# A change to a kernel

A Trainium2 kernel in raw Bass. Each change is traced through the code before it is run; then its result is given, and at the end why.

## The inputs

The reference program's inputs, by name, type and shape:

~~~text
L0_attn_a_hidden_states: float32 [4, 1024, 128]
L0_attn_a_attention_mask: int32 [4, 256]
L0_attn_a_ln_attn_g: float32 [128]
L0_attn_a_ln_attn_b: float32 [128]
L0_attn_a_Wq: float32 [128, 128]
L0_attn_a_bq: float32 [128]
L0_attn_a_Wk: float32 [128, 128]
L0_attn_a_bk: float32 [128]
L0_attn_a_Wv: float32 [128, 128]
L0_attn_a_bv: float32 [128]
L0_attn_a_ln_conv_g: float32 [128]
L0_attn_a_ln_conv_b: float32 [128]
L0_attn_a_conv_w: float32 [128, 32, 4]
L0_attn_a_conv_b: float32 [128]
L0_attn_a_ln_boom_g: float32 [128]
L0_attn_a_ln_boom_b: float32 [128]
L0_attn_a_Wb: float32 [512, 128]
L0_attn_a_bb: float32 [512]
L0_attn_a_Wu: float32 [128, 512]
L0_attn_a_bu: float32 [128]
L0_attn_b_w_in: float32 [384, 128]
L0_attn_b_w_out: float32 [128, 128]
L0_ffn_Wg: float32 [8, 128, 512]
L0_ffn_Wu: float32 [8, 128, 512]
L0_ffn_Wd: float32 [8, 512, 128]
~~~

## The kernel

This version passes the check below. Parts that the changes do not touch are left out, as marked.

~~~python
from contextlib import ExitStack
import concourse.bass as bass
import numpy as np
from concourse import mybir
F32 = mybir.dt.float32
F32R = mybir.dt.float32r
BF16 = mybir.dt.bfloat16
I32 = mybir.dt.int32
BF16_NP = mybir.dt.np(BF16)
ALU = mybir.AluOpType
ACT = mybir.ActivationFunctionType
AX = mybir.AxisListType
P = 128
D = 128
B, S = 4, 1024
TOK = B * S
NT = 512
TILES = TOK // NT
SUB = NT // P
BLK = S // P
# ... lines 21 to 27 left out
HG = 4
NG = HEADS // HG
UNITS = B * NG
PARTS = 3
# ... lines 32 to 35 left out
K2 = K1 + PARTS
HALF = P // 2
MROWS = HG * SUB
SCALE = float(np.float32(1.0) / np.sqrt(np.float32(HD)))
SLOTS = 3
PR = 3
STEPS = [(c, j) for c in (1, 0) for j in range(SUB * c + SUB)]
WIDTH = [(c + 1) * NT - max(c * NT, j * P) for c, j in STEPS]
def in_turns(w):
    return [(0, 1)] if 2 * w <= NT else [(0,), (1,)]
TURNS = [(st, hps) for st in range(len(STEPS)) for hps in in_turns(WIDTH[st])]
NG_S = len(TURNS)
TURNS_TO = [sum(1 for st, _ in TURNS if st <= last) for last in range(len(STEPS))]
MASKED = [st for st, (c, j) in enumerate(STEPS) if j >= c * SUB]
FIRST_OF_C = {1: 0, 0: TURNS_TO[2 * SUB - 1]}
JOBS = ([(1, i, 1, hps) for i in range(SUB, 2 * SUB) for hps in in_turns((i - SUB + 1) * P)]
        + [(1, i, 0, hps) for i in range(SUB, 2 * SUB) for hps in in_turns(NT)]
        + [(0, i, 0, hps) for i in range(SUB) for hps in in_turns((i + 1) * P)])
JOB_WIDTH = [NT if c > kc else (i % SUB + 1) * P for c, i, kc, _ in JOBS]
# ... lines 55 to 60 stand in the diff
STORED = 16 * 8
NEG = -1e30
AT = {"tok": (0, 1), "T1": (2, 4), "copy": (2, 4), "conv": (5, 6), "a1": (6, 7), "T5": (7, 8),
      "stats5": (8, 9), "norm5": (11, 13), "T7": (12, 14), "h2": (12, 14),
      "q": (15, 18), "k": (16, 21), "v": (17, 20),
# ... lines 66 to 77 left out
T_Q, T_K, T_V, T_BOOM, T_DOWN, T_CONV, T_IN, T_OUT = 0, 1, 2, 3, 7, 11, 15, 18
T_COUNT = 19
def build(nc, ap):
    x_in, out = ap["hidden"], ap["out"]
    with ExitStack() as ctx:
        def sb(name, shape, dt=F32, stack=ctx):
            return stack.enter_context(nc.sbuf_tensor(name, shape, dt))
        def sem(name):
            return ctx.enter_context(nc.semaphore(name))
# ... lines 87 to 91 left out
        ident = sb("ident", [P, P])
        later = sb("later", [P, 3, P + HALF], BF16)
# ... lines 94 to 102 left out
        st = sb("st", [P, SUB, 6])
        mv = sb("mv", [P, SUB, 2])
        lnw = sb("lnw", [P, 2, SUB])
        ntok = sb("ntok", [P, NT])
        ps = ctx.enter_context(nc.psum_tensor("ps", [P, 8, NT], F32))
        stp = sb("stp", [P, SUB, 6])
        mvp = sb("mvp", [P, SUB, 2])
# ... lines 110 to 117 stand in the diff
            prow = sb("prow", [PAR_ROWS, P], F32, one)
            wraw = sb("wraw", [P, 15 * P], F32, one)
            convx = sb("convx", [P, TAPS, P], F32, one)
        with ExitStack() as one:
            q2, k2 = (sb(n, [P, 2, S], BF16, one) for n in ("qs2", "ks2"))
            v_tok = sb("v_tok", [P, BLK, D], F32, one)
            rl = sb("rl", [P, SUB, HG], F32, one)
# ... lines 125 to 148 left out
        with ExitStack() as two:
            q0, k0 = (sb(n, [P, 2, S], BF16, two) for n in ("qs0", "ks0"))
            q1, k1 = (sb(n, [P, 2, S], BF16, two) for n in ("qs1", "ks1"))
            with ExitStack() as gg:
                qkp = sb("qkp", [P, RING, 2, PARTS, NT], BF16, gg)
# ... lines 154 to 158 left out
            vp = sb("vp", [P, 2, BLK, HG, 32], F32, two)
            ctxt = sb("ctxt", [P, BLK, D], F32, two)
            ctxT = sb("ctxT", [P, NT], F32, two)
            pr = sb("pr", [P, PR, HG, NT], F32, two)
# ... lines 163 to 165 left out
        md = nc.dram_tensor("md", (4, PARTS, MROWS, P), BF16, kind="Internal").ap()
        names = """x_loaded x_rest_loaded small_loaded zeros pool_setup conv_loaded
# ... lines 168 to 170 left out
            a_n5 a_T7 a_h2 a_q a_k a_v a_cumq a_meanq a_kq a_cumk a_meank a_vq a_a2 a_T9 a_st9 a_mv9
            a_n9 a_T10 a_h3 a_up a_hid0 a_hid1 a_gel a_dn a_y a_T13 a_x1 stored""".split()
        s = {n: sem(n) for n in names}
        FF_NAMES = "st mv rs norm xT xhi xlo gate up silu prod hhi hlo dn y_done y_out yT xadd".split()
        FS = [{n: sem(f"ff{layer}_{n}") for n in FF_NAMES} for layer in range(2)]
# ... lines 176 to 183 stand in the diff
            return ps[:, n, :]
        def xs(blk, n=1):
            return x[:, bass.ds(blk * P + NT, n * P)]
        def col(r):
# ... lines 188 to 213 left out
        def store_qkv(sp, t):
            done, tok = G[f"stored{t % RING}"], slice(t * NT, (t + 1) * NT)
# ... lines 216 to 218 left out
            for m, (i, rows) in [(0, (0, slice(0, 3))), (0, (1, slice(3, 5))), (0, (2, slice(5, 6))),
# ... lines 220 to 222 left out
                sp.dma_start(qkd[m].rearrange("r f t -> f r t")[:, rows, tok],
                             qkp[:, t % RING, m, i, :].unsqueeze(1).to_broadcast([P, copies, NT])).then_inc(done, 16)
            sp.wait_ge(G["vcopy"], t + 1)
            sp.dma_start(vd.rearrange("(n p) d -> p n d", p=P)[:, t * SUB:(t + 1) * SUB, :],
                         v_out[:, t % RING, :].rearrange("p (n d) -> p n d", d=D)).then_inc(done, 16)
        def wait_stored(engine):
# ... lines 229 to 236 stand in the diff
            for half in range(2):
                r = half * HALF
                q.dma_start(qs[n % SLOTS][r + K1:r + K2, :, c * NT:(c + 1) * NT], rows[half]
                            ).then_inc(T[f"m_loaded{c}"], 16)
        def attention_loads(sp):
            def load_unit(n):
                b, g, slot = n // NG, n % NG, n % SLOTS
                for c in (1, 0):
                    tok, at = slice(b * S + c * NT, b * S + (c + 1) * NT), slice(c * NT, (c + 1) * NT)
                    got = T[f"loaded{slot}{c}"]
                    for e in range(2):
                        r, hs = e * HALF, slice(g * HG + 2 * e, g * HG + 2 * e + 2)
                        for m, dst in ((0, qs[slot]), (1, ks[slot])):
                            sp.dma_start(dst[r:r + QK_ROWS, :, at],
                                         qkd[m].rearrange("r (d h) t -> (r d) h t", h=HEADS)[:, hs, tok]).then_inc(got, 16)
                        sp.dma_start(qs[slot][r + QK_ROWS:r + K1, :, at], ap["al_q"][:, hs, at]).then_inc(got, 16)
                        sp.dma_start(ks[slot][r + QK_ROWS:r + K2, :, at], ap["al_k"][:, hs, at]).then_inc(got, 16)
# ... lines 254 to 256 left out
            sp.dma_start(later[:], ap["later"]).then_inc(T["later_loaded"], 16)
            for t in range(TILES):
                if t == TILES - 1:
                    sp.wait_ge(FS[0]["xadd"], TILES + 1)
# ... lines 261 to 270 left out
            for n in range(UNITS):
                if n and n + 2 < UNITS:
                    sp.wait_ge(T["scores"], n * NG_S)
                    load_unit(n + 2)
                if n % NG == NG - 2 and n // NG + 1 < B:
                    sp.wait_ge(T["vp"], n + 2)
# ... lines 277 to 279 left out
                if n + 1 < UNITS:
                    maxima_out(sp, n * 2 + 2)
                    maxima_in(sp, n * 2 + 2, n + 1, 1)
        def w_in_blocks(dst):
            for m, src in enumerate((bank(3)[:, 3 * P:4 * P], bank(4)[:, 0:P], bank(4)[:, P:2 * P])):
                to = dst[:, m * D:(m + 1) * D]
# ... lines 286 to 294 stand in the diff
            return buf[:, :, 0:len(hps) * w].rearrange("p e (a w) -> p e a w", w=w)
        def part(t, m, i):
            return qkp[:, t % RING, m, i, :]
        @block.sync
        def _(sp):
# ... lines 300 to 311 left out
            with sp.Fori(0, TILES) as t:
                sp.wait_ge(FS[1]["xadd"], t + 2)
# ... lines 314 to 317 left out
        def _(pool):
            g = nc.gpsimd
            steps = [0]
            def setup(ins):
                steps[0] += 1
                ins.then_inc(s["pool_setup"], 1)
                pool.wait_ge(s["pool_setup"], steps[0])
# ... lines 325 to 330 stand in the diff
            setup(g.memset(hT[:, 0:TAPS - 1], 0.0))
            setup(g.memset(convx[:], 0.0))
            pool.wait_ge(s["conv_loaded"], 16)
            for gr in range(CONV_GROUPS):
                r = slice(gr * GW, (gr + 1) * GW)
                setup(g.tensor_copy(convx[r, :, gr * GW:(gr + 1) * GW],
                                    convraw[r, :].rearrange("o (i k) -> o k i", k=TAPS)))
            assert steps[0] == SETUP_MATRICES
            def late_setup():
                setup(g.iota(rinv[:].bitcast(I32), pattern=[[1, S]], base=1, channel_multiplier=0))
            def norms_of_input(lo, hi):
                pool.wait_ge(s["a_mvx"], hi)
                done = [10 if lo else 0]
                def link(ins):
                    done[0] += 1
                    ins.then_inc(s["a_lnx"], 1)
                    pool.wait_ge(s["a_lnx"], done[0])
# ... lines 348 to 351 left out
                link(g.tensor_tensor(tmp[0], var, e, ALU.add))
                link(g.tensor_tensor(L[L_RSTD], tmp[0], h, ALU.pow))
                link(g.tensor_tensor(tmp[1], L[L_RSTD], L[L_RSTD], ALU.mult))
                link(g.tensor_tensor(tmp[2], tmp[1], var, ALU.mult))
                link(g.tensor_tensor(tmp[3], tmp[2], e, ALU.add))
                link(g.tensor_tensor(tmp[0], tmp[3], h, ALU.pow))
                link(g.tensor_tensor(L[L_BOTH], tmp[0], L[L_RSTD], ALU.mult))
                link(g.tensor_tensor(tmp[1], mean, L[L_BOTH], ALU.mult))
                link(g.tensor_tensor(L[L_BOTH_BIAS], z, tmp[1], ALU.subtract))
                link(g.tensor_tensor(L[L_MEAN], mean, z, ALU.add))
            def inner_norm(base, got, n_got, u):
                sl, one = slice(u * SUB, (u + 1) * SUB), slice(0, SUB)
                pool.wait_ge(got, n_got)
                done = [0]
                def link(ins):
                    done[0] += 1
                    ins.then_inc(s["a_pool"], 1)
                    pool.wait_ge(s["a_pool"], base + done[0])
                link(g.tensor_tensor(lna[:, 0, sl], mva[:, sl, 1], eps[:, one], ALU.add))
                link(g.tensor_tensor(lna[:, 1, sl], lna[:, 0, sl], half[:, one], ALU.pow))
                link(g.tensor_tensor(lna[:, 2, sl], mva[:, sl, 0], lna[:, 1, sl], ALU.mult))
                link(g.tensor_tensor(lna[:, 3, sl], zeros[:, one], lna[:, 2, sl], ALU.subtract))
# ... lines 374 to 391 left out
            for p in range(2 * CH):
# ... lines 393 to 395 left out
                if p in SPLIT_AT[:3]:
                    r = SPLIT_AT.index(p)
                    pool.wait_ge(s["split_hi"], r * 3 + 3)
                    for m in range(3):
                        g.tensor_tensor(w_lo[m][:, r * S:(r + 1) * S], raw[r % 2][m][:],
                                        w_hi[m][:, r * S:(r + 1) * S].bitcast(F32),
                                        ALU.subtract).then_inc(s["split_lo"], 1)
# ... lines 403 to 407 left out
            def project_step(t, r):
# ... lines 409 to 411 left out
                if r == 8:
                    for m in range(2):
                        pool.wait_ge(G["second"], t * 2 + m + 1)
                        g.tensor_tensor(part(t, m, 2), qkr[:, t % 2, m, :], part(t, m, 1),
                                        ALU.subtract).then_inc(G["third"], 1)
# ... lines 417 to 420 left out
            def ffn_beside_sequences(f):
# ... lines 422 to 429 left out
                            norm(i * 2 + (p // CH + 1))
                for p in range(2 * CH):
                    if p == NORM_AT[0]:
                        norm(TILES - 1)
# ... lines 434 to 456 stand in the diff
            def transpose4(dst, src):
                for j in range(SUB):
                    mm = pe.transpose(dst[:, j * P:(j + 1) * P], src[:, j * P:(j + 1) * P], ident[:])
                return mm
# ... lines 461 to 531 left out
            pe.wait_ge(s["pool_setup"], SETUP_MATRICES)
            for p in range(AT["T1"][0] + 1):
                sequence_step(0, p, first=True)
            pe.wait_ge(s["pool_setup"], SETUP_MATRICES)
            pe.wait_ge(s["small_loaded"], 16 * N_SMALL)
            for t in range(T_COUNT):
                if T_CONV <= t < T_IN:
                    src = convx[:, t - T_CONV, :]
                else:
                    r = t if t < T_CONV else t - TAPS
                    src = wraw[:, r * P:(r + 1) * P]
                mm = pe.transpose(bank(t // 4)[:, (t % 4) * P:(t % 4 + 1) * P], src, ident[:])
            mm.then_inc(s["wraw_T"], 1)
            pe.transpose(bank(7)[:, 0:PAR_ROWS], prow[:, :], ident[0:PAR_ROWS, 0:PAR_ROWS]).then_inc(s["par_T"], 1)
# ... lines 546 to 573 left out
            def ffn(f, sequences):
# ... lines 575 to 588 left out
                def pair(i, last):
                    for h in range(2):
                        t = i * 2 + h
                        end = last and h == 1
                        for c in range(CH):
# ... lines 594 to 598 left out
                            if c == NORM_AT[h] + 4 and not end:
                                pe.wait_ge(f["xadd"], t + 1)
# ... lines 601 to 626 left out
                if not sequences:
                    pe.wait_ge(f["xadd"], TILES + 1)
            def attention():
                def hide_later(dst, tables):
                    for at, n in enumerate(tables):
                        for e in range(2):
                            r = slice(e * HALF, (e + 1) * HALF)
                            mm = pe.matmul(dst[e][:, at * HALF:(at + 1) * HALF], later[r, n, 0:P],
                                           later[r, n, P:P + HALF], start=False, stop=n == tables[-1])
                    return mm
                def take_max(k, slot, buf):
                    c, i, kc, hps = JOBS[k]
                    w, diag = JOB_WIDTH[k], c == kc
                    for a, hp in enumerate(hps):
                        dst = [buf[:, e, a * w:(a + 1) * w] for e in range(2)]
                        for e in range(2):
                            r = slice(e * HALF, e * HALF + K1)
                            mm = pe.matmul(dst[e], qs[slot][r, hp, i * P:(i + 1) * P],
                                           ks[slot][r, hp, kc * NT:kc * NT + w], start=True, stop=not diag)
# ... lines 646 to 658 stand in the diff
                            r = slice(e * HALF, e * HALF + K2)
                            mm = pe.matmul(dst[e], ks[slot][r, hp, j * P:(j + 1) * P], qs[slot][r, hp, q0:q0 + w],
                                           start=True, stop=st not in MASKED)
                        if st in MASKED:
                            mm = hide_later([d[:, 0:HALF] for d in dst], (2,))
                    mm.then_inc(T["scores"], 1)
                def weigh(n, st):
                    c, j = STEPS[st]
                    q0 = max(c * NT, j * P) - c * NT
                    pe.wait_ge(T["exp"], n * NG_S + TURNS_TO[st])
                    if st in MASKED:
                        pe.wait_ge(T["masked"], n * len(MASKED) + MASKED.index(st) + 1)
                    if j == 0 and n * 2 + 1 - c > 0:
                        pe.wait_ge(T["o_out"], n * 2 + 1 - c)
                    for h in range(HG):
                        mm = pe.matmul(ps[32 * h:32 * h + 32, 6, q0:NT], vp[:, n % 2, j, h, :],
                                       pr[:, st % PR, h, 0:NT - q0], start=(j == 0),
                                       stop=(j == SUB * c + SUB - 1))
                    if j == SUB * c + SUB - 1:
                        mm.then_inc(T["pv"], 1)
                def result_T(n, c):
                    pe.wait_ge(T["o_out"], n * 2 + 2 - c)
                    transpose4(bank(7), ntok).then_inc(T["oT"], 1)
                def context_T(b, u):
                    pe.wait_ge(T["ctx"], b * (2 * NG) + 2 * NG)
                    if u == 1:
                        pe.wait_ge(T["xadd"], b * 2 + 1)
                    transpose4(bank(7), ctxt[:, u * SUB:(u + 1) * SUB, :].rearrange("p j d -> p (j d)")
                               ).then_inc(T["cT"], 1)
                def project_out(b, u):
                    pe.wait_ge(T["c_out"], b * 2 + u + 1)
                    for j in range(SUB):
# ... lines 691 to 749 stand in the diff
                        transpose4(bank(7), ntok).then_inc(FS[1]["xT"], 1)
                pe.wait_ge(T["later_loaded"], 16)
                k = 0
                for r in range(PROJECT_STEPS):
                    project_step(TILES - 1, r)
                    for _ in range(JOBS_BESIDE[r]):
                        if k in (0, JOBS_KC1):
                            pe.wait_ge(T[f"loaded0{1 if k == 0 else 0}"], LOADS)
                        if k >= 2:
                            pe.wait_ge(T["reduced"], k - 1)
                        take_max(k, 0, beside(k))
# ... lines 761 to 775 stand in the diff
                    context_T(B - 1, u)
                    project_out(B - 1, u)
                pe.wait_ge(T["xadd"], B * 2)
            pe.wait_ge(s["split_lo"], 12)
# ... lines 780 to 783 left out
        def _(act):
            a = nc.scalar
            load_rows(act)
            def small_matrices():
                act.wait_ge(s["wraw_T"], 1)
                for k in range(4):
                    w = min(T_IN - 4 * k, 4) * P
                    a.copy(wt[:, k * NT:k * NT + w], bank(k)[:, 0:w]).then_inc(s["wt_ready"], 1)
                for dst, src in w_in_blocks(win_hi):
                    a.copy(dst, src).then_inc(s["wt_ready"], 1)
                a.copy(wout[:], bank(4)[:, 2 * P:3 * P]).then_inc(s["wt_ready"], 1)
                act.wait_ge(s["par_ready"], 1)
            def sequence_step(b, p, first=False):
                for u in range(2):
                    src, sl = bank(5 + u), slice(u * NT, (u + 1) * NT)
# ... lines 799 to 807 left out
                    if p == AT["copy"][u]:
# ... lines 809 to 811 left out
                    for name, got, done in (("norm5", "a_pool", "a_n5"), ("norm9", "a_pool", "a_n9")):
                        if p == AT[name][u]:
                            act.wait_ge(s[got], b * 16 + 4 * u + (4 if name == "norm5" else 12))
                            for j in blocks:
                                a.activation(a0_tok[:, j * P:(j + 1) * P], src[:, (j % SUB) * P:(j % SUB + 1) * P],
                                             ACT.Identity, bias=lna[:, 3, j:j + 1],
                                             scale=lna[:, 1, j:j + 1]).then_inc(s[done], 1)
                    for name, got, done, bias, scale in (("h2", "a_T7", "a_h2", R_ATTN_B, R_ATTN_G),
                                                         ("h3", "a_T10", "a_h3", R_BOOM_B, R_BOOM_G)):
                        if p == AT[name][u]:
                            act.wait_ge(s[got], b * 2 + u + 1)
                            a.activation(h2T[:, sl], src, ACT.Identity, bias=col(bias),
                                         scale=col(scale)).then_inc(s[done], 1)
                    if u == 0 and p in UP_AT[0:4]:
                        n = UP_AT.index(p)
# ... lines 827 to 833 left out
            for p in range(2 * CH):
# ... lines 835 to 837 left out
                if p in SPLIT_AT:
                    r = SPLIT_AT.index(p)
                    act.wait_ge(s[f"raw_loaded{r % 2}"], (r // 2 + 1) * 48)
                    for m in range(3):
                        a.copy(w_hi[m][:, r * S:(r + 1) * S], raw[r % 2][m][:]).then_inc(s["split_hi"], 1)
            def project_step(t, r):
                if r == 3:
                    act.wait_ge(G["xT"], t + 1)
                    a.copy(xp_hi[:], bank(5)).then_inc(G["xhi"], 1)
# ... lines 847 to 853 left out
                if r == 7:
                    act.wait_ge(G["v"], t + 1)
                    a.copy(v_out[:, t % RING, :], bank(5)).then_inc(G["vcopy"], 1)
                if r == 8:
                    for m in range(2):
                        act.wait_ge(G["rest"], t * 2 + m + 1)
                        a.copy(part(t, m, 1), qkr[:, t % 2, m, :]).then_inc(G["second"], 1)
            def ffn(f, sequences):
                def silu(c):
                    a.activation(sg[:, c % 2, :], bank(c % 2), ACT.Silu).then_inc(f["silu"], 1)
                def split_input(h):
                    a.copy(xn_hi[:, h, :], bank(7)).then_inc(f["xhi"], 1)
                def pair(i, last):
                    for h in range(2):
                        t = i * 2 + h
                        end = last and h == 1
                        for c in range(CH):
# ... lines 871 to 877 left out
                            a.copy(h_hi[:, c % 2, :], hid[:, c % 4, :]).then_inc(f["hhi"], 1)
                            if c == 0:
                                act.wait_ge(f["y_done"], t + 1)
                                a.copy(yS[:], bank(4)).then_inc(f["y_out"], 1)
# ... lines 882 to 897 left out
                a.copy(yS[:], bank(4)).then_inc(f["y_out"], 1)
            def attention():
                def place_values(b, g):
                    act.wait_ge(T["v_loaded"], b * 16 + 16)
                    a.copy(vp[:, g % 2, :, :, 0:HD],
                           v_tok[:, :, g * HG * HD:(g + 1) * HG * HD].rearrange("p j (h d) -> p j h d", h=HG)
                           ).then_inc(T["vp"], 1)
                def result_out(n, c):
                    at = n * 2 + 1 - c
                    act.wait_ge(T["pv"], at + 1)
# ... lines 908 to 913 stand in the diff
                        act.wait_ge(T["proj"], b * 2 + 1)
                    a.copy(ctxT[:], bank(7)).then_inc(T["c_out"], 1)
                def unit(n):
                    b, g = divmod(n, NG)
                    more = n < UNITS - 1
                    for k, (st, hps) in enumerate(TURNS):
                        w = WIDTH[st]
# ... lines 921 to 943 stand in the diff
                for n in range(UNITS):
                    unit(n)
                result_out(UNITS - 1, 0)
                for u in range(2):
# ... lines 948 to 952 left out
        def _(dve):
# ... lines 954 to 956 left out
            def parameters():
# ... lines 958 to 960 left out
                for (dst, src), (hi, _) in zip(w_in_blocks(win_lo), w_in_blocks(win_hi)):
                    v.tensor_tensor(dst, src, hi.bitcast(F32), ALU.subtract).then_inc(s["wt_ready"], 1)
            def positions():
                dve.wait_ge(s["pool_setup"], SETUP_MATRICES + 1)
# ... lines 965 to 967 left out
            def norm_steps(f, st=st, mv=mv, lnw=lnw, ntok=ntok):
                def stats4(t, n0):
                    for j in range(SUB):
                        v.bn_stats(st[:, j, :], xs(t * SUB + j)).then_inc(f["st"], 1)
                    dve.wait_ge(f["st"], n0 + SUB)
                    v.memset(fence[:], 0.0)
                    for j in range(SUB):
                        v.bn_aggr(mv[:, j, :], st[:, j, :]).then_inc(f["mv"], 1)
                def norm4(t):
                    for j in range(SUB):
                        v.tensor_scalar(ntok[:, j * P:(j + 1) * P], xs(t * SUB + j), mv[:, j, 0:1],
                                        lnw[:, 1, j:j + 1], ALU.subtract, ALU.mult).then_inc(f["norm"], 1)
                return stats4, norm4
            def first_norm(f, step):
# ... lines 982 to 987 left out
                if step == 5:
                    dve.wait_ge(f["xhi"], 1)
                    v.tensor_tensor(xn_lo[:, 0, :], bank(7), xn_hi[:, 0, :].bitcast(F32),
                                    ALU.subtract).then_inc(f["xlo"], 1)
# ... lines 992 to 1005 left out
            def sequence_step(b, p):
# ... lines 1007 to 1009 left out
                for u in range(2):
                    sl = slice(u * NT, (u + 1) * NT)
                    if p == AT["tok"][u]:
                        for j in range(SUB * u, SUB * (u + 1)):
                            v.tensor_scalar(a0_tok[:, j * P:(j + 1) * P], xs(b * BLK + j), lns[:, L_MEAN, j:j + 1],
                                            lns[:, L_RSTD, j:j + 1], ALU.subtract, ALU.mult).then_inc(s["a_tokd"], 1)
# ... lines 1016 to 1067 left out
            for p in range(2 * CH):
# ... lines 1069 to 1084 left out
                if p == SPLIT_AT[3]:
                    dve.wait_ge(s["split_hi"], 12)
                    for m in range(3):
                        v.tensor_tensor(w_lo[m][:, 3 * S:], raw[1][m][:], w_hi[m][:, 3 * S:].bitcast(F32),
                                        ALU.subtract).then_inc(s["split_lo"], 1)
            dve.wait_ge(s["a_lnx"], 20)
            def project_step(t, r):
                stats4, norm4 = norm_steps(G, stp, mvp, lnp, ntok2)
                if r == 0:
                    dve.wait_ge(FS[0]["xadd"], t + 2)
# ... lines 1095 to 1098 left out
                if r == 3:
                    dve.wait_ge(G["xhi"], t + 1)
                    v.tensor_tensor(xp_lo[:], bank(5), xp_hi[:].bitcast(F32), ALU.subtract).then_inc(G["xlo"], 1)
                if r in (6, 7):
# ... lines 1103 to 1106 left out
                    v.scalar_tensor_tensor(qkr[:, t % 2, m, :], bank(5 + m), SCALE if m == 0 else 1.0,
                                           part(t, m, 0), ALU.mult, ALU.subtract).then_inc(G["rest"], 1)
            def ffn(f, sequences):
# ... lines 1110 to 1112 left out
                def split_input(h):
                    v.tensor_tensor(xn_lo[:, h, :], bank(7), xn_hi[:, h, :].bitcast(F32),
                                    ALU.subtract).then_inc(f["xlo"], 1)
                def pair(i, last):
                    for h in range(2):
                        t = i * 2 + h
                        end = last and h == 1
                        for c in range(CH):
# ... lines 1121 to 1126 left out
                            v.tensor_tensor(h_lo[:, c % 2, :], hid[:, c % 4, :], h_hi[:, c % 2, :].bitcast(F32),
                                            ALU.subtract).then_inc(f["hlo"], 1)
                            if c == 5:
                                dve.wait_ge(f["yT"], t + 1)
                                v.tensor_tensor(xs(t * SUB - SUB, SUB), xs(t * SUB - SUB, SUB), bank(7),
                                                ALU.add).then_inc(f["xadd"], 1)
# ... lines 1133 to 1159 left out
                pair(TILES // 2 - 1, True)
                dve.wait_ge(f["yT"], TILES + 1)
                v.tensor_tensor(xs(TILES * SUB - SUB, SUB), xs(TILES * SUB - SUB, SUB), bank(7),
                                ALU.add).then_inc(f["xadd"], 1)
            def attention():
# ... lines 1165 to 1189 stand in the diff
                    dve.wait_ge(T["oT"], at + 1)
                    v.reciprocal(rl[:], src[:, :, :, HD]).then_inc(T["onorm"], 1)
                    dve.wait_ge(T["onorm"], at + 1)
                    v.tensor_tensor(
                        ctxt[:, c * SUB:(c + 1) * SUB, g * HG * HD:(g + 1) * HG * HD].rearrange(
                            "p t (h d) -> p t h d", h=HG),
                        src[:, :, :, 0:HD], rl[:].unsqueeze(3).to_broadcast([P, SUB, HG, HD]),
                        ALU.mult).then_inc(T["ctx"], 1)
                def add_projection(b, u):
                    dve.wait_ge(T["proj"], b * 2 + u + 1)
                    v.tensor_tensor(xs(b * BLK + u * SUB, SUB), xs(b * BLK + u * SUB, SUB), bank(7),
                                    ALU.add).then_inc(T["xadd"], 1)
                def unit(n):
                    b, g = divmod(n, NG)
# ... lines 1204 to 1218 stand in the diff
                            normalise(n, g, 1)
                            if not more:
                                first_norm(FS[1], 3)
                k = 0
                for r in range(PROJECT_STEPS):
                    project_step(TILES - 1, r)
# ... lines 1225 to 1232 stand in the diff
                normalise(UNITS - 1, NG - 1, 0)
                for u in range(2):
                    add_projection(B - 1, u)
            ffn(FS[0], True)
# ... lines 1237 to 1243 stand in the diff
         "ln_boom_g": "attn_a_ln_boom_g", "ln_boom_b": "attn_a_ln_boom_b",
         "Wq": "attn_a_Wq", "Wk": "attn_a_Wk", "Wv": "attn_a_Wv", "bq": "attn_a_bq",
         "bk": "attn_a_bk", "bv": "attn_a_bv", "Wb": "attn_a_Wb", "bb": "attn_a_bb",
         "Wu": "attn_a_Wu", "bu": "attn_a_bu", "w_in": "attn_b_w_in", "w_out": "attn_b_w_out",
         "Wg": "ffn_Wg", "Wu8": "ffn_Wu", "Wd": "ffn_Wd"}
# ... lines 1249 to 1255 left out
def alibi_rows():
    slope = (2.0 ** (-8.0 / HEADS * (np.arange(HEADS, dtype=np.float32) + 1.0))).astype(np.float32)
    pos = np.arange(S)
    cut = [(pos // P * P).astype(BF16_NP), (pos % P).astype(BF16_NP)]
    k_rows = np.ones((AL_ROWS + PARTS, HEADS, S), BF16_NP)
    q_rows = np.zeros((AL_ROWS, HEADS, S), BF16_NP)
    r = 0
    for c in cut:
        for p in bf16_parts(slope, PARTS):
# ... lines 1265 to 1268 left out
def later_steps():
    out = np.zeros((P, 3, P + HALF), BF16_NP)
    p, line = np.arange(P)[:, None] % HALF, np.arange(P)[None, :]
    for hf in range(2):
        part = line[:, hf * HALF:(hf + 1) * HALF]
        r = p + hf * HALF
        out[:, hf, 0:P], out[:, hf, P:] = line < r, NEG * (part >= r)
    out[:, 2, 0:P], out[:, 2, P:] = line >= p + 1, NEG * (line[:, 0:HALF] < p + 1)
# ... lines 1277 to 1292 left out
~~~

## The check

Each version is built for the chip and then run in the instruction-level simulator with its race detector on. The run must end, and the outputs must be finite and agree with the reference within bounds. A version can fail by a data race, a semaphore race, a deadlock, NaN or inf, wrong values, a read of memory that it has not written, or a refusal by the build. The simulator fills memory that was never written with NaN and refuses most reads of bytes that still belong to an earlier tile.

## Change 1, to the kernel above

~~~diff
--- before.py
+++ after.py
@@ -55,6 +55,13 @@
 JOBS_C1 = sum(1 for job in JOBS if job[0] == 1)
 JOBS_KC1 = sum(1 for job in JOBS if job[2] == 1)
 assert len(JOBS) == NG_S
+JOBS_AT = [2, 1, 1, 1, 1, 1, 0, 1, 0, 2, 1, 1, 1, 1, 1, 1, 1, 2, 1, 0]
+VALUES_AT = [4, 6, 8, 9, 11, 12, 15, 16, 17, 18, 20, 21]
+JOBS_TO = [sum(JOBS_AT[:k]) for k in range(NG_S + 1)]
+assert JOBS_TO[-1] == NG_S
+SCORE_POS = [k + JOBS_TO[k] for k in range(NG_S)]
+JOB_POS = [sum(1 for n in JOBS_TO[1:] if n <= job) + 1 + job for job in range(NG_S)]
+BUFFERS = 3
 PROJECT_STEPS, PROJECT_FROM = 9, 1
 JOBS_BESIDE = [0, 4, 4, 4, 3, 3, 2, 0, 0]
 RING = 3
@@ -110,8 +117,10 @@
         lnp = sb("lnp", [P, 2, SUB])
         negm = sb("negm", [P, 2, MROWS])
         negp = sb("negp", [P, 2, MROWS])
-        mpart = sb("mpart", [MROWS, PARTS, P], BF16)
-        mres = sb("mres", [MROWS, P])
+        mq = sb("mq", [P, PARTS, MROWS], BF16)
+        mrest = sb("mrest", [P, MROWS])
+        mpart = sb("mpart", [PARTS * MROWS, P], BF16)
+        identb = sb("identb", [P, P], BF16)
         convraw = x[:, 0:GW * TAPS]
         with ExitStack() as one:
             raw0 = [sb(f"raw0{m}", [P, S], F32, one) for m in range(3)]
@@ -176,8 +185,8 @@
         PREP_NAMES = "st mv rs norm xT xhi xlo qk v first rest second third vcopy stored0 stored1 stored2".split()
         G = {n: sem(f"prep_{n}") for n in PREP_NAMES}
         ATT_NAMES = """init v_loaded loaded00 loaded01 loaded10 loaded11 loaded20 loaded21 m_loaded0 m_loaded1 vp
-            later_loaded scores exp masked pv o_out oT onorm ctx job reduced combined mT m_split
-            m_parts m_stored cT c_out proj xadd""".split()
+            later_loaded scores exp masked pv o_out oT onorm ctx job reduced combined m_split mT m_out
+            m_stored cT c_out proj xadd""".split()
         T = {n: sem(f"att_{n}") for n in ATT_NAMES}
         block = ctx.enter_context(nc.Block())
         def bank(n):
@@ -229,8 +238,8 @@
             for slot in range(RING):
                 engine.wait_ge(G[f"stored{slot}"], STORED * len(range(slot, TILES, RING)))
         def maxima_out(q, e):
-            q.wait_ge(T["m_parts"], e * 3 + 3)
-            q.dma_start(md[e % 4].rearrange("i r q -> r i q"), mpart[:]).then_inc(T["m_stored"], 16)
+            q.wait_ge(T["m_out"], e + 1)
+            q.dma_start(md[e % 4].rearrange("i r q -> (i r) q"), mpart[:]).then_inc(T["m_stored"], 16)
         def maxima_in(q, e, n, c):
             q.wait_ge(T["m_stored"], e * 16 + 16)
             rows = md[e % 4].rearrange("i (e a n) q -> e i a (n q)", e=2, a=2)
@@ -286,9 +295,15 @@
                 if m < 2:
                     to, src = to.rearrange("p (d h) -> p h d", h=HEADS), src.rearrange("p (h d) -> p h d", h=HEADS)
                 yield to, src
-        def ring(n, k, job):
-            at = (2 * (n * NG_S + k) + job) % 3
+        def ring(n, pos):
+            at = (n * 2 * NG_S + pos) % BUFFERS
             return ps[:, 2 * at:2 * at + 2, :]
+        def issued_to(n, pos):
+            scores_to = n * NG_S + sum(1 for p in SCORE_POS if p <= pos)
+            jobs_to = min(n + 1 + sum(1 for p in JOB_POS if p <= pos) / NG_S, UNITS) * NG_S
+            return scores_to, round(jobs_to)
+        def splits_to(e):
+            return (e + 1) * 4
         def beside(k):
             return ps[:, 2 * (k % 2):2 * (k % 2) + 2, :]
         def heads(buf, hps, w):
@@ -325,6 +340,7 @@
             setup(g.memset(ident[:], 0.0))
             setup(g.affine_select(out=ident[:], in_=ident[:], compare_op=ALU.not_equal, fill=1.0, base=0,
                                   pattern=[[-1, P]], channel_multiplier=1))
+            setup(g.tensor_copy(identb[:], ident[:]))
             setup(g.memset(half[:], -0.5))
             setup(g.memset(eps[:], EPS))
             setup(g.memset(zeros[:], 0.0))
@@ -434,23 +450,44 @@
                     if p >= PROJECT_FROM:
                         project_step(*divmod(p - PROJECT_FROM, PROJECT_STEPS))
             ffn_beside_sequences(FS[0])
+            def split_max(e):
+                c, done = 1 - e % 2, [splits_to(e - 1) if e else 0]
+                def link(ins):
+                    done[0] += 1
+                    ins.then_inc(T["m_split"], 1)
+                    pool.wait_ge(T["m_split"], done[0])
+                if c == 1:
+                    pool.wait_ge(T["combined"], e // 2 + 1)
+                else:
+                    pool.wait_ge(T["reduced"], (e // 2 + 1) * NG_S)
+                if e:
+                    pool.wait_ge(T["mT"], e)
+                link(g.tensor_copy(mq[:, 0, :], negm[:, c, :]))
+                link(g.tensor_tensor(mrest[:], negm[:, c, :], mq[:, 0, :], ALU.subtract))
+                link(g.tensor_copy(mq[:, 1, :], mrest[:]))
+                link(g.tensor_tensor(mq[:, 2, :], mrest[:], mq[:, 1, :], ALU.subtract))
+            def mask_step(n, st):
+                pool.wait_ge(T["exp"], n * NG_S + TURNS_TO[st])
+                seen = pr[:, st % PR, :, HALF:P]
+                g.affine_select(out=seen, in_=seen, compare_op=ALU.is_ge, fill=0.0, base=HALF,
+                                pattern=[[0, HG], [1, HALF]], channel_multiplier=-1).then_inc(T["masked"], 1)
             def attention():
                 for r in range(PROJECT_STEPS):
+                    if r == 5:
+                        split_max(0)
                     project_step(TILES - 1, r)
                 wait_stored(pool)
                 g.memset(vp[:], 0.0).then_inc(T["init"], 1)
                 pool.wait_ge(T["init"], 1)
                 g.memset(vp[:, :, :, :, HD:HD + 1], 1.0).then_inc(T["init"], 1)
                 pool.wait_ge(T["init"], 2)
-            def mask_step(n, st):
-                pool.wait_ge(T["exp"], n * NG_S + TURNS_TO[st])
-                seen = pr[:, st % PR, :, HALF:P]
-                g.affine_select(out=seen, in_=seen, compare_op=ALU.is_ge, fill=0.0, base=HALF,
-                                pattern=[[0, HG], [1, HALF]], channel_multiplier=-1).then_inc(T["masked"], 1)
             attention()
             for n in range(UNITS):
+                split_max(n * 2 + 1)
                 for st in MASKED:
                     mask_step(n, st)
+                    if st == 2 * SUB - 1 and n + 1 < UNITS:
+                        split_max(n * 2 + 2)
             ffn(FS[1])
         @block.tensor
         def _(pe):
@@ -646,13 +683,19 @@
                         if diag:
                             mm = hide_later([d[:, w - P:w] for d in dst], (0, 1))
                     mm.then_inc(T["job"], 1)
-                def maxima_T(c):
-                    pe.transpose(bank(7)[0:MROWS, 0:P], negm[:, c, :], ident[:]).then_inc(T["mT"], 1)
+                def maxima_T(e):
+                    pe.wait_ge(T["m_split"], splits_to(e))
+                    pe.matmul(bank(7)[0:PARTS * MROWS, 0:P], mq[:].rearrange("p i r -> p (i r)"), identb[:],
+                              start=True, stop=True).then_inc(T["mT"], 1)
                 def scores(n, k):
                     st, hps = TURNS[k]
                     c, j = STEPS[st]
                     slot, w, q0 = n % SLOTS, WIDTH[st], max(c * NT, j * P)
-                    buf = ring(n, k, 0)
+                    buf = ring(n, SCORE_POS[k])
+                    read_to = issued_to(n, SCORE_POS[k] - BUFFERS)
+                    if read_to[0] > 0:
+                        pe.wait_ge(T["exp"], read_to[0])
+                    pe.wait_ge(T["reduced"], read_to[1])
                     for a, hp in enumerate(hps):
                         dst = [buf[:, e, a * w:(a + 1) * w] for e in range(2)]
                         for e in range(2):
@@ -691,59 +734,62 @@
                         mm = pe.matmul(bank(7)[:, j * P:(j + 1) * P], ctxT[:, j * P:(j + 1) * P],
                                        wout[:], start=True, stop=True)
                     mm.then_inc(T["proj"], 1)
+                def next_max(n, k):
+                    nxt = (n + 1) % SLOTS
+                    if k in (0, JOBS_KC1):
+                        pe.wait_ge(T[f"loaded{nxt}{1 if k == 0 else 0}"], ((n + 1) // SLOTS + 1) * LOADS)
+                    read_to = issued_to(n, JOB_POS[k] - BUFFERS)
+                    if read_to[0] > 0:
+                        pe.wait_ge(T["exp"], read_to[0])
+                    pe.wait_ge(T["reduced"], read_to[1])
+                    take_max(k, nxt, ring(n, JOB_POS[k]))
                 def unit(n):
                     b, g = divmod(n, NG)
                     more = n < UNITS - 1
-                    for k, (st, hps) in enumerate(TURNS):
+                    for k in range(NG_S):
                         for c in range(2):
                             if k == FIRST_OF_C[c]:
                                 pe.wait_ge(T[f"m_loaded{c}"], n * 32 + 32)
-                        pe.wait_ge(T["reduced"], (n + 1) * NG_S + (k - 1 if n or k else 0) if more else (n + 1) * NG_S)
-                        if not more:
-                            pe.wait_ge(T["exp"], n * NG_S + k - 2)
                         scores(n, k)
-                        if k == 0:
-                            pe.wait_ge(T["vp"], n + 1)
-                        for m, done in ((n, k), (n - 1, k + NG_S)):
-                            if m >= 0 and done - 1 in TURNS_TO:
-                                weigh(m, TURNS_TO.index(done - 1))
-                        if more:
-                            nxt = (n + 1) % SLOTS
-                            if k in (0, JOBS_KC1):
-                                pe.wait_ge(T[f"loaded{nxt}{1 if k == 0 else 0}"], ((n + 1) // SLOTS + 1) * LOADS)
-                            if n * NG_S + k:
-                                pe.wait_ge(T["exp"], n * NG_S + k)
-                            take_max(k, nxt, ring(n, k, 1))
                         if k == 2:
                             if n:
                                 pe.wait_ge(T["ctx"], n * 2 - 1)
                             else:
-                                pe.wait_ge(T["m_split"], 1)
-                            pe.wait_ge(T["reduced"], (n + 1) * NG_S)
-                            maxima_T(0)
-                        if k == 5 and n:
-                            pe.wait_ge(T["m_split"], n * 2 + 2)
+                                pe.wait_ge(T["m_out"], 1)
+                            maxima_T(n * 2 + 1)
+                        if k == 4 and n:
+                            pe.wait_ge(T["m_out"], n * 2 + 2)
                             result_T(n - 1, 0)
                         if g == 0 and n:
                             if k in (7, 10):
                                 context_T(b - 1, (k - 7) // 3)
                             if k in (9, 12):
                                 project_out(b - 1, (k - 9) // 3)
-                        if k == 14 and more:
+                        if k == 15 and more:
                             if n == 0:
-                                pe.wait_ge(T["m_split"], 2)
+                                pe.wait_ge(T["m_out"], 2)
                             elif g == 0:
                                 pe.wait_ge(T["xadd"], b * 2)
                             else:
                                 pe.wait_ge(T["ctx"], n * 2)
-                            pe.wait_ge(T["combined"], n + 2)
-                            maxima_T(1)
+                            maxima_T(n * 2 + 2)
                         if k == 18:
                             if more:
-                                pe.wait_ge(T["m_split"], n * 2 + 3)
+                                pe.wait_ge(T["m_out"], n * 2 + 3)
                             else:
                                 pe.wait_ge(T["ctx"], n * 2)
                             result_T(n, 1)
+                        if more:
+                            for job in range(JOBS_TO[k], JOBS_TO[k + 1]):
+                                next_max(n, job)
+                        for st in range(len(STEPS)):
+                            if n and VALUES_AT[st] == NG_S + k:
+                                weigh(n - 1, st)
+                        for st in range(len(STEPS)):
+                            if VALUES_AT[st] == k:
+                                if st == 0:
+                                    pe.wait_ge(T["vp"], n + 1)
+                                weigh(n, st)
                     if not more:
                         pe.wait_ge(T["ctx"], n * 2 + 1)
                         pe.wait_ge(FS[1]["norm"], SUB)
@@ -761,15 +807,15 @@
                         k += 1
                     if r == 5:
                         pe.wait_ge(FS[0]["xadd"], TILES + 1)
-                        pe.wait_ge(T["combined"], 1)
-                        maxima_T(1)
+                        maxima_T(0)
                 pe.wait_ge(G["vcopy"], TILES)
                 pe.wait_ge(G["rest"], TILES * 2)
                 wait_stored(pe)
                 for n in range(UNITS):
                     unit(n)
-                for st in (len(STEPS) - 2, len(STEPS) - 1):
-                    weigh(UNITS - 1, st)
+                for st in range(len(STEPS)):
+                    if VALUES_AT[st] >= NG_S:
+                        weigh(UNITS - 1, st)
                 pe.wait_ge(FS[1]["xlo"], 1)
                 result_T(UNITS - 1, 0)
                 for u in range(2):
@@ -908,6 +954,11 @@
                     if at:
                         act.wait_ge(T["oT"], at)
                     a.copy(ntok[:], bank(6)).then_inc(T["o_out"], 1)
+                def maxima_copy(e):
+                    act.wait_ge(T["mT"], e + 1)
+                    if e:
+                        act.wait_ge(T["m_stored"], e * 16)
+                    a.copy(mpart[:], bank(7)[0:PARTS * MROWS, 0:P]).then_inc(T["m_out"], 1)
                 def context_out(b, u):
                     act.wait_ge(T["cT"], b * 2 + u + 1)
                     if u == 1:
@@ -921,23 +972,29 @@
                         act.wait_ge(T["scores"], n * NG_S + k + 1)
                         a.activation(pr[:, st % PR, :, :].rearrange("p (e a) q -> p e a q", e=2)[
                                          :, :, hps[0]:hps[-1] + 1, 0:w],
-                                     heads(ring(n, k, 0), hps, w), ACT.Exp).then_inc(T["exp"], 1)
+                                     heads(ring(n, SCORE_POS[k]), hps, w), ACT.Exp).then_inc(T["exp"], 1)
                         if k == 0 and n == 0:
                             act.wait_ge(T["init"], 2)
                             place_values(0, 0)
-                        if k == 2 and n:
+                        if k == 1 and n:
                             result_out(n - 1, 0)
-                        if k == 3 and more:
+                        if k == 3:
+                            maxima_copy(n * 2 + 1)
+                        if k == 5 and more:
                             place_values((n + 1) // NG, (n + 1) % NG)
                         if g == 0 and n and k in (8, 11):
                             context_out(b - 1, (k - 8) // 3)
                         if k == 16:
+                            if more:
+                                maxima_copy(n * 2 + 2)
                             result_out(n, 1)
                         if k == NG_S - 1 and not more:
                             act.wait_ge(FS[1]["xT"], 1)
                             a.copy(xn_hi[:, 0, :], bank(7)).then_inc(FS[1]["xhi"], 1)
                 for r in range(PROJECT_STEPS):
                     project_step(TILES - 1, r)
+                    if r == 5:
+                        maxima_copy(0)
                     if r == 7:
                         maxima_out(act, 0)
                 maxima_in(act, 0, 0, 1)
@@ -1165,25 +1222,14 @@
                 def reduce_job(k, buf, base):
                     c, i, kc, hps = JOBS[k]
                     to = (negp[:, kc, :] if c == 1 else negm[:, 0, :]).rearrange("p (e a n) -> p e a n", e=2, a=2)
+                    if k in (0, JOBS_C1) and base:
+                        dve.wait_ge(T["m_split"], splits_to(base // NG_S * 2 - (2 if c == 1 else 1)))
                     dve.wait_ge(T["job"], base + (k + 1))
                     v.tensor_reduce(to[:, :, hps[0]:hps[-1] + 1, i % SUB], heads(buf, hps, JOB_WIDTH[k]),
                                     AX.X, ALU.max, negate=True).then_inc(T["reduced"], 1)
                     if k == JOBS_C1 - 1:
                         dve.wait_ge(T["reduced"], base + JOBS_C1)
                         v.tensor_tensor(negm[:, 1, :], negp[:, 0, :], negp[:, 1, :], ALU.min).then_inc(T["combined"], 1)
-                def split_max(e):
-                    src = bank(7)[0:MROWS, 0:P]
-                    if e:
-                        dve.wait_ge(T["m_stored"], e * 16)
-                    dve.wait_ge(T["mT"], e + 1)
-                    v.tensor_copy(mpart[:, 0, :], src).then_inc(T["m_parts"], 1)
-                    dve.wait_ge(T["m_parts"], e * 3 + 1)
-                    v.tensor_tensor(mres[:], src, mpart[:, 0, :], ALU.subtract).then_inc(T["m_split"], 1)
-                    dve.wait_ge(T["m_split"], e + 1)
-                    v.tensor_copy(mpart[:, 1, :], mres[:]).then_inc(T["m_parts"], 1)
-                    dve.wait_ge(T["m_parts"], e * 3 + 2)
-                    v.tensor_tensor(mpart[:, 2, :], mres[:], mpart[:, 1, :],
-                                    ALU.subtract).then_inc(T["m_parts"], 1)
                 def normalise(n, g, c):
                     src = bank(7).rearrange("p (t h w) -> p t h w", t=SUB, h=HG)
                     at = n * 2 + 1 - c
@@ -1204,15 +1250,11 @@
                     more = n < UNITS - 1
                     for k in range(NG_S):
                         if more:
-                            reduce_job(k, ring(n, k, 1), (n + 1) * NG_S)
-                        if k == 3:
-                            split_max(n * 2 + 1)
-                        if k == 6 and n:
+                            reduce_job(k, ring(n, JOB_POS[k]), (n + 1) * NG_S)
+                        if k == 5 and n:
                             normalise(n - 1, (g - 1) % NG, 0)
                         if g == 0 and n and k in (10, 13):
                             add_projection(b - 1, (k - 10) // 3)
-                        if k == 15 and more:
-                            split_max(n * 2 + 2)
                         if k == 15 and not more:
                             first_norm(FS[1], 0)
                         if k == 19:
@@ -1225,8 +1267,6 @@
                     for _ in range(JOBS_BESIDE[r]):
                         reduce_job(k, beside(k), 0)
                         k += 1
-                    if r == 5:
-                        split_max(0)
                 for n in range(UNITS):
                     unit(n)
                 first_norm(FS[1], 5)
@@ -1237,7 +1277,7 @@
             attention()
             ffn(FS[1], False)
 LOADS = 16 * 8
-SETUP_MATRICES = 11
+SETUP_MATRICES = 12
 NAMES = {"hidden": "attn_a_hidden_states", "conv_w": "attn_a_conv_w", "conv_b": "attn_a_conv_b",
          "ln_conv_g": "attn_a_ln_conv_g", "ln_conv_b": "attn_a_ln_conv_b",
          "ln_attn_g": "attn_a_ln_attn_g", "ln_attn_b": "attn_a_ln_attn_b",
~~~

### Trace

1. The diff, in order.
 - Constants: `JOBS_AT`, `VALUES_AT`, `JOBS_TO`, `SCORE_POS`, `JOB_POS` and `BUFFERS = 3` are added.
 - SBUF: `mpart` becomes [48, 128] bf16 and `mres` goes. `mq`, `mrest` and `identb` come.
 - Semaphores: `m_parts` is replaced by `m_out`.
 - `maxima_out` stores `mpart` as `(i r) q`. `ring` takes a position, and `issued_to` and `splits_to` are new.
 - Pool: one more setup op (`identb`), `split_max`, and `mask_step` moved up.
 - PE: `maxima_T` is now a bf16 matmul into bank 7. `scores` carries its own waits, `next_max` is new, and the order inside `unit` is changed.
 - ACT: `maxima_copy`, with `result_out` at k 1 and `place_values` at k 5.
 - DVE: `split_max` is removed, `reduce_job` waits on `m_split`, and `normalise` is at k 5.
 - `SETUP_MATRICES` goes from 11 to 12.

2. Tables. WIDTH is 512 for five steps, then 384, 256, 128, then 512, 384, 256, 128. TURNS_TO = [2,4,6,8,10,12,13,14,16,18,19,20], so NG_S = 20. JOBS has 6+8+6 = 20 entries, JOBS_KC1 = 6, JOBS_C1 = 14. JOBS_TO = [0,2,3,4,5,6,7,7,8,8,10,11,12,13,14,15,16,17,19,20,20]. SCORE_POS = 0,3,5,7,9,11,13,14,16,17,20,22,24,26,28,30,32,34,37,39. JOB_POS = 1,2,4,6,8,10,12,15,18,19,21,23,25,27,29,31,33,35,36,38. Together they fill 0..39 once each, in PE issue order.

3. Can a ring buffer be overwritten before it is read? The item at `pos` waits for exp and reduced counts covering everything up to `pos - 3`. At pos 3 (score 1), `issued_to(n, 0)` gives n*20+1 exps, which covers score 0 in the same buffer. At pos 0 the argument is -3, giving all n*20 exps and (n+1)*20 reductions, more than enough. In the last unit `min(..., UNITS)` caps the reductions at the real total. Banks 0 to 5 are safe.

4. Are `pr` slots reused too early? Exp waits only on `scores`, so `weigh(st)` must be issued before the first scores turn of st+3. The Trainium skill's TensorE page says MATMULs complete in program order. VALUES_AT against those first turns: 4<6, 6<8, 8<10, 9<12, 11<13, 12<14, 15<16, 16<18, 17<19, 18<20, 20<22, 21<24. Every pair holds.

5. Pool split. `mq[:, 0]`, `mrest`, `mq[:, 1]`, `mq[:, 2]` are written in a linked chain, four increments per event, matching `(e + 1) * 4`. Its overwrite of `mq` waits `mT >= e`, so the earlier matmul has read. Next writes of `negm`: at base (n+1)*20, job 0 waits for split 2n (which read `negm[:, 1]`), and job 14 waits for split 2n+1 (which read `negm[:, 0]`). That closes the hazard; `negp` is covered too, because split 2n itself waited on `combined`. All operands are SBUF, which Pool may touch.

6. `maxima_T`: lhsT is [128, 48] bf16 and rhs is `identb` [128, 128], giving [48, 128] fp32 in one bank. ACT copies it to `mpart`, after `m_stored >= e*16`. Row order i-major matches `(i r)`. The values are already bf16, so nothing is rounded away. The extra setup op makes 12, equal to the new constant.

7. Now the PE order inside a turn. Old order: `scores(n, k)`, weigh, `take_max(k, ...)`, then the bank 7 work. New order: `scores`, bank 7 work, then `for job in range(JOBS_TO[k], JOBS_TO[k + 1])`, then weigh. So a bank 7 step that waits on DVE must not need a DVE action placed behind a job of the same turn. Such waits are checked next, turn by turn.

8. k = 2 and k = 4. At k = 2 PE waits `ctx >= 2n-1`, from DVE k = 19 of the previous unit, and `m_split`, which Pool produces after (n+1)*20 reductions, all of whose jobs were issued before this unit. At k = 4 it waits for `m_out`, given by ACT at k = 3, and `o_out`, given by ACT at k = 1 once `weigh(n-1, 11)` is issued at PE k = 1. Both go through.

9. k = 7, first batch change (g == 0, n = NG, b = 1). `context_T(0, 0)` waits `ctx >= 2*NG`. DVE gives it in `normalise` at its k = 5, behind `reduce_job(5)`. Job 5 is issued at PE k = 4 (JOBS_TO[4..5] = 5..6). This goes through. At k = 9 `project_out(0, 0)` needs `c_out`, from ACT k = 8, and it goes through. PE then issues jobs 8 and 9 at k = 9.

10. k = 10, same unit. PE runs `scores(n, 10)`, then `context_T(b - 1, (k - 7) // 3)` with u = 1, which does `pe.wait_ge(T["xadd"], b * 2 + 1)` on the inner b = 0: `xadd >= 1`. Who raises `xadd` first? Only `add_projection(0, 0)`. DVE calls it at `k in (10, 13)`, after `reduce_job(k, ring(n, JOB_POS[k]), (n + 1) * NG_S)` of the same trip, so after `reduce_job(10)`.

11. `reduce_job(10)` waits `job >= (n+1)*20 + 11`. Jobs issued by PE when it reaches `context_T` at k = 10: 20 beside the projection, 20 per earlier unit, and JOBS_TO[10] = 10 in this one, making (n+1)*20 + 10. Recount of JOBS_AT[0..9]: 2+1+1+1+1+1+0+1+0+2 = 10. Job 10 is in `range(JOBS_TO[10], JOBS_TO[11])` = {10}, which stands after `context_T` in the same PE trip. The count is one short.

12. Could something else break the cycle? `more` is true at n = NG because B = 4, so DVE does run the reduction. `T["job"]` is incremented only by `take_max` on PE, whose program is stopped at the `xadd` wait. `xadd` is 0 because no batch has been added before. PE waits for DVE and DVE waits for PE's next job. In the old code `take_max(10)` preceded `context_T`, so the same DVE order worked there.

13. Other places. At k = 13 on DVE the second add follows `reduce_job(13)`; job 13 is issued at PE k = 13, and PE next needs that add at k = 15, so it would go through. Combined at job 13 precedes `maxima_T` at k = 15. ACT k = 16 needs `mT` from k = 15 and `pv` from the weigh at k = 16, both reachable.

14. Forecast: ring, slots, split chain and shapes all hold up, but in the first unit of the second batch the tensor engine stops at turn 10 on `xadd >= 1` while the vector engine stops on job 10. The cycle is in program order and independent of timing, so a deadlock is expected before any output is compared.

Verdict before the run: it deadlocks (chance of passing: 3 in 100).

### Result

The version deadlocked.

~~~text
DeadlockException: Deadlock detected!
simulate(): machine quiescent with 24 timeline(s) still parked — deadlock:
  core 0 I-1149: parked on SemWait { wait: SyncWait { sync_type: semaphore, id: 224, ant_name: Some("att_exp"), wait_mode: sem_ge_imm, wait_value: Some(92), wait_reg: None }, receive_overhead_ns: 35 }
  core 0 I-13020: parked on SemWait { wait: SyncWait { sync_type: semaphore, id: 223, ant_name: Some("att_scores"), wait_mode: sem_ge_imm, wait_value: Some(92), wait_reg: None }, receive_overhead_ns: 8 }
  core 0 I-16166: parked on SemWait { wait: SyncWait { sync_type: semaphore, id: 231, ant_name: Some("att_job"), wait_mode: sem_ge_imm, wait_value: Some(111), wait_reg: None }, receive_overhead_ns: 7 }
[cut]
~~~

## Trying a fix

Steps 10 to 12 found this fault. `att_job` 111 is (4+1)*20+11, so `reduce_job(10)` of unit 4. `att_scores` 92 and `att_exp` 92 are the exp wait of turn 11 and the Pool wait of mask step 5. The list is cut, and the `att_xadd` wait is not shown.

~~~diff
--- before.py
+++ after.py
@@ -1254,6 +1254,6 @@
                         if k == 5 and n:
                             normalise(n - 1, (g - 1) % NG, 0)
-                        if g == 0 and n and k in (10, 13):
-                            add_projection(b - 1, (k - 10) // 3)
+                        if g == 0 and n and k in (9, 12):
+                            add_projection(b - 1, (k - 9) // 3)
                         if k == 15 and not more:
                             first_norm(FS[1], 0)
~~~

The first add now follows `reduce_job(9)`; job 9 and `project_out` both stand in turn 9 of the tensor engine, ahead of the `xadd` wait in turn 10. The second follows job 12, issued in turn 12 together with its projection. Later waits only get their counts sooner. Bank 7 keeps its chain of `proj` and `xadd`. The risk is a race or stall in the parts not yet reached, chiefly the last unit, whose waits recount as satisfiable. Chance of passing: 85 in 100.

The patched version passed the check.

The run confirms that the first add behind job 9 and the second behind job 12 clear the stop, and that the rest of the check passes; the patched version was not run on a chip. The patch cures the fault and keeps the whole change. The forecast's "Later waits only get their counts sooner" is false for `reduced`: `reduce_job(10)` and `reduce_job(13)` now stand behind the adds, so their increments come after them. The `proj` waits of the adds hold nothing up there, since `project_out` precedes jobs 9 and 12 on the tensor engine.

## Why change 1 failed

The rule comes from the code: a semaphore wait is met only if the awaited increment does not itself depend on an instruction that stands after the wait in the same engine's program. Before the change, `take_max(k, ...)` preceded `context_T` in each turn, which protected the same vector order. A chip would hang too, as the Trainium skill's page on debugging hangs lists unsatisfiable waits as a cause.

The trace in hindsight. Steps 10 to 12 decided it, and their count of issued jobs holds: JOBS_TO[10] = 10. Step 7 set the right question by noting that bank 7 work now precedes the jobs of a turn. Step 13 recounted the second add at k = 13 as passable; the patched version moves it to 12 along with the first, and no run tested whether that half was needed. The ring, `pr` and split lines that steps 3 to 5 argue for stand unchanged in the patched version, which passed the check.

To carry over. When a kernel's per-turn issue order is changed on one engine, recount for each semaphore wait now placed before an issue whether the awaited increment depends, directly or through other engines, on that issue or on anything else behind the wait. Turns that only some units run need the same count.
